# A change to a kernel

A Trainium2 kernel in raw Bass. Each change is traced through the code before it is run; then its result is given, and at the end why.

## The inputs

From the reference program:

~~~python
kernel_name = 'mk_gnn_preln_d2_gnn_r32_39b532'
~~~

The reference program's inputs, by name, type and shape:

~~~text
x: float32 [50000, 256]
src: int32 [25000]
dst: int32 [25000]
edge_attr_10: float32 [25000, 10]
edge_attr_4: float32 [25000, 4]
L0_gnn_w_00_0: float32 [64, 64]
L0_gnn_w_11_0: float32 [64, 64]
L0_gnn_w_01_1: float32 [64, 64]
L0_gnn_w_10_1: float32 [64, 64]
L0_gnn_fc_w1: float32 [10, 64]
L0_gnn_fc_w2: float32 [64, 1]
L1_gnn_W: float32 [8, 256, 32]
L1_gnn_a: float32 [8, 64]
~~~

## The kernel

This version passes the check below. Parts that the changes do not touch are left out, as marked.

~~~python
from contextlib import ExitStack
import numpy as np
import concourse.bass as bass
from concourse import mybir
P = 128
NODES, EDGES, FEAT = 50000, 25000, 256
MUL = 64
HEADS, HID = 8, 32
HIDDEN = 64
TILES = -(-EDGES // P)
EPAD = TILES * P
G = 4
NG = TILES // G
HALF = TILES // 2
GE = G * P
UW = 4 * P
HW = HID + 1
FW = HEADS * HW
# ... lines 19 to 21 left out
TINY = 1.0e-30
SLOPE = 0.2
LEN_IN = 10
# ... lines 25 to 28 left out
D = 5
DK = 4
R3 = 3
# ... lines 32 to 38 stand in the diff
BATCH = 3
BATCHES = -(-NG // BATCH)
KEEP = G * FEAT + GE
LAG = 3 * G
CHUNKS = (NG + 1) // 2
LEN_COLS = -(-CHUNKS // 4) * GE
COPY_ROWS = 500
COPY_RUN = 5
COPY_SLOTS = 2
COPIES = NODES // COPY_ROWS
COPY_ROUNDS = COPIES // COPY_SLOTS
assert TILES % G == 0 and COPY_ROWS % COPY_RUN == 0 and COPIES * COPY_ROWS == NODES and 2 * Q * Q == EPAD
W_SCALE = float(1.0 / np.sqrt(2.0 * MUL) * 1.679177 / np.sqrt(64.0) / np.sqrt(16.0))
W_SCALE_11 = float(W_SCALE / np.sqrt(3.0))
RADIAL_SCALE = float(1.0 / np.sqrt(10.0))
# ... lines 54 to 58 left out
def wait_past(eng, sem, value):
    if value > 0:
        eng.wait_ge(sem, value)
# ... lines 62 to 64 left out
def there(g):
    return 0 <= g < NG
def edges_of(g):
    return slice(g * GE, (g + 1) * GE)
def turns_of(slot, depth):
    return len(range(slot, NG, depth))
def by_edge(table, g):
# ... lines 72 to 77 stand in the diff
    act.add_instruction(mybir.InstLoadActFuncSet(name=nc.get_next_instruction_name(), act_func_set_id=EXP_LN_SET, ins=[], outs=[]))
class Shared:
    pass
def load_lens(eng, sh, lens, done):
    by_group = lens.rearrange("r (g e) -> r g e", e=GE)
    for h in range(2):
        for b in range(4):
            groups = by_group[:, h * CHUNKS + b:min((h + 1) * CHUNKS, NG):4]
            into = sh.lens[32 * b + h * LEN_IN:32 * b + (h + 1) * LEN_IN].rearrange("r (k e) -> r k e", e=GE)
            eng.dma_start(into[:, 0:groups.shape[1]], groups).then_inc(done, 16)
def load_rows(eng, sh, padded, done):
    for k in range(3):
        eng.dma_start(sh.seen[:, k], padded[k:k + EPAD].rearrange("(h q p) -> q h p", h=2, p=P)).then_inc(done, 16)
# ... lines 91 to 103 left out
def order_edges(nc, io, sh):
    PARTS = 4
    PART = EPAD // PARTS
    with ExitStack() as ctx:
# ... lines 108 to 139 left out
        ctx.enter_context(nc.allow_non_contiguous_dma(reason="single columns of the records, where edges are unsorted"))
# ... lines 141 to 237 left out
        def _(dve):
            steps = [0]
            def chain(ins):
                steps[0] += 1
                ins.then_inc(dve_step, 1)
                dve.wait_ge(dve_step, steps[0])
# ... lines 244 to 289 left out
        self.shift = sb("shift", [P, depth, G])
# ... lines 291 to 294 left out
        self.rstd = sb("rstd", [P, kept, G])
# ... lines 296 to 303 left out
def statistics(dve, ln, g, rows, mean_read):
    q = g % ln.depth
    for u in range(G):
        last = dve.bn_stats(ln.parts[:, q, u], rows[:, u])
# ... lines 308 to 311 left out
    for u in range(G):
        last = dve.bn_aggr(ln.mean_var[:, q, u], ln.parts[:, q, u])
# ... lines 314 to 319 left out
def guess_inverse_std(act, ln, g, eps):
    q = g % ln.depth
    act.wait_ge(ln.mean_done, g + 1)
    wait_past(act, ln.guess_ready, g)
    act.activation(ln.log_var[:], ln.mean_var[:, q, :, 1], ACT.Ln, bias=eps[:]).then_inc(ln.log_done, 1)
    act.wait_ge(ln.log_done, g + 1)
    wait_past(act, ln.rstd_ready, g - ln.depth + 1)
    act.activation(ln.guess[:, q], ln.log_var[:], ACT.Exp, scale=-0.5).then_inc(ln.guess_ready, 1)
def inverse_std(dve, ln, g):
# ... lines 329 to 331 left out
    dve.scalar_tensor_tensor(ln.factor[:], ln.mean_var[:, q, :, 1], EPS, ln.guess[:, q], ALU.add, ALU.mult).then_inc(ln.newton_step, 1)
# ... lines 333 to 335 left out
    dve.scalar_tensor_tensor(ln.rstd[:, g % ln.kept], ln.factor[:], 1.5, ln.guess[:, q], ALU.add, ALU.mult).then_inc(ln.rstd_ready, 1)
def shift_by_mean(dve, ln, g):
    q = g % ln.depth
    dve.wait_ge(ln.rstd_ready, g + 1)
    dve.scalar_tensor_tensor(ln.shift[:, q], ln.mean_var[:, q, :, 0], -1.0, ln.rstd[:, g % ln.kept], ALU.mult, ALU.mult).then_inc(ln.shift_ready, 1)
def layers(nc, io, sh):
    with ExitStack() as ctx, ExitStack() as early:
        def tensor(stack, name, shape, dt=F32):
            return stack.enter_context(nc.sbuf_tensor(name, shape, dt))
        sem = lambda name: ctx.enter_context(nc.semaphore(name))
        sems = lambda name, n: [sem(f"{name}{s}") for s in range(n)]
        ps = sh.psum
        rows = tensor(ctx, "rows", [P, D, G, FEAT])
        keep = tensor(ctx, "keep", [P, D, KEEP])
# ... lines 350 to 357 stand in the diff
        scaled = tensor(ctx, "scaled", [P, G, 4])
        starts = tensor(ctx, "starts", [Q, 2])
        delta = tensor(ctx, "delta", [Q, 2, Q + 1])
        rank = tensor(ctx, "rank", [P, Q])
        matched = tensor(ctx, "matched", [P, G, Q])
# ... lines 363 to 365 left out
        rstd_less = tensor(ctx, "rstd_less", [P, TILES])
        scale = tensor(ctx, "scale", [P, TILES])
        src_next = tensor(ctx, "src_next", [P, TILES])
# ... lines 369 to 380 stand in the diff
                                          for k in range(4)]
        src_f = tensor(early, "src_f", [HALF, 2, P])
        group_f = tensor(early, "group_f", [1, NG])
        masks = tensor(early, "masks", [HALF, 2, 2, P])
        ends = tensor(early, "ends", [HALF, 2, P])
        continued = tensor(early, "continued", [HALF, 2, 1])
        carried = tensor(early, "carried", [HALF, 2, P])
        same_cols = tensor(early, "same_cols", [P, TILES])
        wprod = tensor(early, "wprod", [P, HEADS, HID])
        early.close()
        run_max = tensor(ctx, "run_max", [P, R3, GE])
# ... lines 392 to 403 left out
        node_rows = tensor(ctx, "node_rows", [P, 1, FEAT])
        node_turned = tensor(ctx, "node_turned", [P, 2, P])
# ... lines 406 to 408 left out
        hidden_done = sem("hidden_done")
# ... lines 410 to 420 left out
        zh_kept = sems("zh_kept", 2)
# ... lines 422 to 425 left out
        sum_done = sem("sum_done")
        sum_out = sem("sum_out")
        msg_done = sem("msg_done")
        msg_out = sem("msg_out")
        z_done = sem("z_done")
        zturn_done = sem("zturn_done")
# ... lines 432 to 434 left out
        ranks_ready = sem("ranks_ready")
# ... lines 436 to 439 left out
        found_step = sem("found_step")
        from_ready = sem("from_ready")
        scale_ready = sem("scale_ready")
        node_in = sem("node_in")
        node_looked_up = sem("node_looked_up")
        node_found = sem("node_found")
        node_turn_done = sem("node_turn_done")
        node_turn_out = sem("node_turn_out")
# ... lines 448 to 473 left out
        def _(sp):
            def copy(k):
                slot = k % COPY_SLOTS
                wait_past(sp, sh.copied[slot], 16 * (k // COPY_SLOTS))
                some = slice(k * COPY_ROWS, (k + 1) * COPY_ROWS)
                sp.dma_start(io.nodes[some].rearrange("(a b) c -> a (b c)", b=COPY_RUN),
                             io.x[some].rearrange("(a b) c -> a (b c)", b=COPY_RUN)).then_inc(sh.copied[slot], 16)
            def load_masks(j):
                q = j % R3
                wait_past(sp, run_max_done, j - R3 + 1)
                sp.dma_start(scan_mask[:, q], io.masks[:, edges_of(j)].partition_broadcast(SK)).then_inc(masks_in[q], 16)
            def load_kept(j):
                slot = j % D
                if j < D:
                    sp.wait_ge(stored[slot], 16 * turns_of(slot, D))
                    sp.wait_ge(normz.relu_done, NG * G)
# ... lines 490 to 494 left out
            def keep_rows(g):
                sp.wait_ge(norm0.relu_done, (g + 1) * G)
                sp.dma_start(by_edge(io.h_rows, g), rows[:, g % D]).then_inc(rows_kept[g % D], 16)
            def keep_target(g):
                sp.wait_ge(z_done, g + 1)
                sp.wait_ge(prod_ready, g + 1)
# ... lines 501 to 513 stand in the diff
                    sp.wait_ge(msg_done, NG * G)
                else:
                    sp.wait_ge(total_done, (b - 1) * BATCH * G)
                sp.dma_start(sh.from_prev[P - 1:P, b % 2, 0:groups * GE],
                             io.carried[b * BATCH * GE:(b * BATCH + groups) * GE].unsqueeze(0)).then_inc(carried_in[b % 2], 16)
            sp.wait_ge(rows_made, 1)
            sp.dma_start(io.carried.rearrange("(h q p) -> q h p", h=2, p=P), carried[:]).then_inc(rows_stored, 16)
# ... lines 521 to 531 stand in the diff
                if there(g - 5):
# ... lines 533 to 553 stand in the diff
                    load_masks(j + 2)
        @block.gpsimd
        def _(pool):
# ... lines 557 to 561 left out
            def scatter(g, u):
                t = g * G + u
                pool.indirect_dma_start(io.nodes, bass.IndirectOffsetOnAxis(ap=sh.end_rows[:, t:t + 1], axis=0),
                                        target[g % D][:, u], None, bounds_check=bound, oob_is_err=False).then_inc(out_scattered[g % D], 16)
# ... lines 566 to 571 left out
            for g in range(NG):
# ... lines 573 to 575 left out
                if g >= D:
                    wait_past(pool, stored[g % D], 16 * (g // D))
                    wait_past(pool, normz.relu_done, (g - D + 1) * G)
                for u in range(G):
                    gather(target, io.x, sh.own_rows, g, u, own_in)
                    if there(g + 4):
# ... lines 582 to 585 left out
            for slot in range(2):
                pool.wait_ge(zh_kept[slot], 16 * turns_of(slot, 2))
            for g in range(4):
                pool.wait_ge(from_ready, g + 1)
                for u in range(G):
                    gather(by_slot, io.h_rows, from_rows, g, u, rows_in)
                if g == 0:
# ... lines 593 to 606 stand in the diff
                            pool.wait_ge(result_ready, 2 * (j - 4) + u // 2 + 1)
                        scatter(j - 4, u)
# ... lines 609 to 611 left out
        def _(dve):
            done = [0]
            def chain(ins):
                done[0] += 1
                ins.then_inc(dve_step, 1)
                dve.wait_ge(dve_step, done[0])
# ... lines 618 to 651 left out
            def ranks():
# ... lines 653 to 655 left out
                last, value = prod[0:Q, 1, 0:2, 0:2 * Q], prod[0:Q, 1, 2:4, 0:2 * Q]
# ... lines 657 to 675 left out
            def products(g):
# ... lines 677 to 705 left out
            def targets(g):
                slot = g % D
                dve.wait_ge(msg_out, (g + 1) * G)
                dve.wait_ge(own_in[slot], 16 * G * (g // D + 1))
                dve.tensor_tensor(target[slot], target[slot], msg[:, g % 2], ALU.add).then_inc(z_done, 1)
                dve.wait_ge(z_done, g + 1)
                statistics(dve, normz, g, target[slot], normz.shift_ready)
            def target_bias(g):
                wait_past(dve, normz.relu_done, (g - R3 + 1) * G)
                inverse_std(dve, normz, g)
                shift_by_mean(dve, normz, g)
            def scores_out(g):
                dve.wait_ge(scored, (g + 1) * G)
                dve.tensor_tensor(sh.scores[:, NB + g * G:NB + (g + 1) * G],
                                  ps[:, 6 + g % 2, 0:G * HEADS].rearrange("p (u h) -> p u h", u=G),
                                  sh.not_end[:, g * G:(g + 1) * G].unsqueeze(2).broadcast_to([P, G, HEADS]), ALU.add).then_inc(score_out, 1)
            def source_stats(g):
                slot = g % D
                dve.wait_ge(rows_in[slot], 16 * G * (g // D + 1))
                statistics(dve, norm0, g, rows[:, slot], norm0.rstd_ready)
                minus_mean(dve, norm0, g)
            def mark_steps(n, cols):
                q = n % 3
                dve.wait_ge(src_row_in[q], 16 * (n // 3 + 1))
                wait_past(dve, looked_up, n - 1)
                for h in range(2):
                    last = dve.tensor_scalar(steps[:, n % 2, h, 0:cols], src_row[:, q, 0:cols], starts[:, h:h + 1], None, ALU.is_ge)
                last.then_inc(steps_ready, 1)
            def find_rows(j, bank):
                some = slice(j * G, (j + 1) * G)
# ... lines 736 to 741 stand in the diff
                                                    accum_out=place_in[:, u:u + 1])
                last.then_inc(matches_done, 1)
                dve.wait_ge(matches_done, j + 1)
                wait_past(dve, from_ready, j)
                dve.tensor_tensor(found_at[:], by_tile[:, :, Q], place_in[:], ALU.add).then_inc(found_step, 1)
                dve.scalar_tensor_tensor(missed[:], place_in[:], 0.0, rstd_less[:, some], ALU.is_equal, ALU.mult).then_inc(found_step, 1)
                dve.wait_ge(found_step, j * 2 + 1)
                dve.tensor_tensor(from_rows[:, some], found_at[:], sh.edge[:, some], ALU.max).then_inc(from_ready, 1)
                dve.wait_ge(found_step, j * 2 + 2)
# ... lines 751 to 758 stand in the diff
            def maxima(j):
                q = j % R3
                dve.wait_ge(scores_in, j + 1)
                dve.wait_ge(masks_in[q], 16 * (j // R3 + 1))
                if j == 0:
                    before = -BIG
                else:
                    dve.wait_ge(run_max_done, j)
                    before = run_max[0:HEADS, (j - 1) % R3, GE - 1:GE]
                dve.tensor_tensor_scan(ps[0:HEADS, 6], scan_mask[0:HEADS, q, 0], ps[0:HEADS, 6], before,
                                       ALU.add, ALU.max).then_inc(max_done, 1)
# ... lines 770 to 773 left out
                dve.tensor_tensor_scan(run_max[0:SK, q, ::-1], scan_mask[:, q, 1, ::-1], ps[0:SK, 6, ::-1],
                                       sh.after[:, j:j + 1], ALU.add, ALU.max).then_inc(run_max_done, 1)
# ... lines 776 to 795 left out
            def rescale(j):
                dve.wait_ge(total_out, j * G)
                dve.tensor_tensor(carry[:], weighted[:, j % 2, G, :, HID:HW].broadcast_to([P, HEADS, HW]),
                                  total[:, (j - 1) % R3, G - 1], ALU.mult).then_inc(carry_ready, 1)
            def quotients(j):
# ... lines 801 to 803 left out
                dve.reciprocal(inv[:], total[:, j % R3, :, :, HID]).then_inc(result_step, 1)
                dve.wait_ge(result_step, j * 3 + 1)
                for h in range(2):
                    two = slice(2 * h, 2 * h + 2)
                    dve.tensor_tensor(shared_out[:, two].rearrange("p g (h d) -> p g h d", h=HEADS), total[:, j % R3, two, :, 0:HID],
                                      inv[:, two].unsqueeze(3).broadcast_to([P, 2, HEADS, HID]), ALU.mult).then_inc(result_step, 1)
                dve.wait_ge(kept_in[slot], 16 * (j // D + 1))
                for h in range(2):
                    two = slice(2 * h, 2 * h + 2)
                    dve.wait_ge(result_step, j * 3 + 2 + h)
                    dve.tensor_tensor(target[slot][:, two], target[slot][:, two], shared_out[:, two], ALU.add).then_inc(result_ready, 1)
            columns()
            row_marks()
            source_stats(0)
            source_stats(1)
# ... lines 819 to 825 stand in the diff
                    target_bias(g - 3)
                if there(g + 2):
                    source_stats(g + 2)
                if there(g - 2):
# ... lines 830 to 850 stand in the diff
            dve.tensor_copy(sh.after[S2:SK, 0:NG - 1], ps[S2:SK, 7, 1:NG]).then_inc(next_ready, 1)
            for j in range(NG + 3):
                if there(j - 1):
                    logits(j - 1)
                if there(j):
# ... lines 856 to 866 stand in the diff
        @block.tensor
        def _(pe):
            def hidden_chunk(c):
                b, k = c % 4, c // 4
                both = c + CHUNKS < NG
                some = slice(32 * b, 32 * b + (2 if both else 1) * LEN_IN)
                n = (2 if both else 1) * HIDDEN
                wait_past(pe, hidden_done, c - 3)
                pe.matmul(ps[0:n, c % 4], sh.fc1[some, 0:n], sh.lens[some, k * GE:(k + 1) * GE],
                          start=True, stop=True).then_inc(hidden_in, 1)
            def factors(c):
                both = c + CHUNKS < NG
                n = (2 if both else 1) * HIDDEN
                h = 2 if both else 1
                pe.wait_ge(hidden_done, c + 1)
                wait_past(pe, factor_out, c)
                if c >= 2:
# ... lines 884 to 890 stand in the diff
                if u == 0:
                    pe.wait_ge(prod_ready, g + 1)
                wait_past(pe, sum_out, k - 1)
                for c in range(UW // P):
                    last = pe.matmul(ps[:, u % 2, tile_cols(c)], prod[:, g % 2, u, tile_cols(c)],
                                     sel[g % D][:, u], start=(c == 0), stop=True, skip_group_check=True)
                last.then_inc(sum_done, 1)
            def messages(g, u):
                k = g * G + u
                out = ps[:, 4 + u % 2, 0:FEAT]
                vec = out[:, MUL:FEAT].rearrange("p (o m) -> p m o", m=3)
                pe.wait_ge(sum_out, k + 1)
                wait_past(pe, msg_out, k - 1)
                if k == 1:
                    pe.wait_ge(factor_out, 2)
                if u == 3:
                    pe.wait_ge(factor_out, min(g + 3, CHUNKS))
                pe.matmul(out[:, 0:MUL], summed[:, u % 2, tile_cols(0)], sh.w_a[:], start=True, stop=False, skip_group_check=True)
                for m in range(3):
                    last = pe.matmul(vec[:, m], summed[:, u % 2, tile_cols(1 + m)], sh.w_b[:], start=False, stop=(k == 0), skip_group_check=True)
                if k:
                    b = g // BATCH
                    if u == 0 and g % BATCH == 0 or k == 1:
                        pe.wait_ge(carried_in[b % 2], 16 * (b // 2 + 1))
                    pe.wait_ge(msg_out, k)
                    before = msg[:, g % 2, u - 1] if u else msg[:, (g + 1) % 2, G - 1]
                    at = g % BATCH * GE + u * P
                    last = pe.matmul(out, sh.from_prev[:, b % 2, at:at + P], before, start=False, stop=True, skip_group_check=True)
                last.then_inc(msg_done, 1)
            def turn_target(k):
# ... lines 921 to 927 stand in the diff
                pe.wait_ge(zturn_out, k + 1)
                if u == 0:
                    wait_past(pe, score_out, g - 1)
                for c in range(2):
                    last = pe.matmul(ps[:, 6 + g % 2, u * HEADS:(u + 1) * HEADS], zturned[:, k % R3, c], sh.w_dst[:, c, S2:SK],
                                     start=(c == 0), stop=(c == 1))
                last.then_inc(scored, 1)
# ... lines 935 to 942 stand in the diff
                        last = pe.matmul(ps[0:w, bank, u * (Q + 1):(u + 1) * (Q + 1)], steps[:, n % 2, h, u * P:u * P + w],
                                         delta[:, h], start=(h == 0), stop=(h == 1))
                if (tiles[-1] + 1) * P >= cols:
                    last.then_inc(looked_up, 1)
# ... lines 947 to 949 left out
            for c in range(CHUNKS):
                hidden_chunk(c)
                if c == 9:
                    pe.wait_ge(sh.made, 7)
                    pe.wait_ge(ends_made, 1)
                    for h in range(2):
                        last = pe.transpose(ps[:, 6, h * HALF:(h + 1) * HALF], ends[:, h], sh.ident[0:HALF, 0:HALF])
                    last.then_inc(ends_turned, 1)
                if c in (12, 13):
                    factors(c - 12)
# ... lines 960 to 991 stand in the diff
            def score_nodes():
                pe.wait_ge(node_turn_out, 1)
                pe.wait_ge(score_out, NG)
                for c in range(2):
                    last = pe.matmul(ps[0:SK, 7, 0:NG], sh.w_dst[:, c], node_turned[:, c, 0:NG], start=(c == 0), stop=(c == 1))
                last.then_inc(node_scored, 1)
            def turn(j, u):
# ... lines 999 to 1001 left out
                for c in range(2):
                    last = pe.transpose(ps[:, u % 2, tile_cols(c)], rows[:, j % D, u, tile_cols(c)], sh.ident[:])
                last.then_inc(turn_done, 1)
            def project(j, u):
# ... lines 1006 to 1008 left out
                for c in range(2):
                    last = pe.matmul(ps[:, 2 + u % 2, 0:FW], turned[:, u % 2, c], sh.w_c[:, c].rearrange("p h d -> p (h d)"),
                                     start=(c == 0), stop=(c == 1))
                last.then_inc(wh_done, 1)
            def place_scores(j):
                pe.wait_ge(run_max_done, j)
                for u in range(G):
                    t = j * G + u
                    last = pe.transpose(ps[0:SK, 6, tile_cols(u)], sh.scores[:, t:t + NB + 1].rearrange("p t h -> p (t h)"), sh.ident[:])
            def turn_score(j, u):
                pe.wait_ge(wh_out, j * G + u + 1)
                last = pe.transpose(ps[0:HEADS, 6, tile_cols(u)], wh[:, j % R3, u, :, HID], sh.ident[:])
                if u == G - 1:
                    last.then_inc(scores_in, 1)
            def turn_maxima(j):
# ... lines 1024 to 1030 left out
                for k, block in enumerate(blocks):
                    last = pe.transpose(ps[:, 7, k * SK:(k + 1) * SK], block, sh.ident[0:SK, 0:SK])
# ... lines 1033 to 1044 left out
            def add_carried(j, u):
# ... lines 1046 to 1057 left out
                at = j % BATCH * GE + u * P
                pe.matmul(ps[:, 4 + u % 2, 0:FW], sh.from_prev[:, b % 2, at:at + P], before,
                          start=False, stop=True).then_inc(total_done, 1)
            def group(j):
# ... lines 1062 to 1067 left out
                for u in range(G):
# ... lines 1069 to 1073 left out
                    if u == 2 and looks:
                        wait_past(pe, tops_out, j)
                        pe.wait_ge(next_ready, 1)
                        look_up(nth_lookup(j + AHEAD), GE, 7, range(0, 2))
                    if u == 3 and looks:
                        look_up(nth_lookup(j + AHEAD), GE, 7, range(2, G))
                    if sums:
                        add_carried(j - 2, u)
                if turns:
# ... lines 1083 to 1085 left out
                    place_scores(j + 1)
                    turn_score(j + 1, 0)
# ... lines 1088 to 1098 stand in the diff
                    turn(0, u + 1)
                project(0, u)
                if u == 0:
                    turn_nodes()
                if u == 1:
                    score_nodes()
# ... lines 1105 to 1110 stand in the diff
        def _(act):
# ... lines 1112 to 1118 stand in the diff
                act.activation(sh.factors[:, 0:h, c].rearrange("p h u -> p u h"),
                               ps[:, 5, FEAT:FEAT + 2 * G].rearrange("p (u h) -> p u h", h=2)[:, :, 0:h], ACT.Copy).then_inc(factor_out, 1)
            def sums_out(g, u):
                k = g * G + u
                act.wait_ge(sum_done, k + 1)
                wait_past(act, msg_done, k - 1)
                act.activation(summed[:, u % 2], ps[:, u % 2], ACT.Copy).then_inc(sum_out, 1)
            def message_out(g, u):
                if u == 0:
                    wait_past(act, z_done, g - 1)
                act.wait_ge(msg_done, g * G + u + 1)
                act.activation(msg[:, g % 2, u], ps[:, 4 + u % 2, 0:FEAT], ACT.Copy).then_inc(msg_out, 1)
            def target_relu(k):
# ... lines 1132 to 1140 stand in the diff
                act.wait_ge(zturn_done, k + 1)
                act.activation(zturned[:, k % R3], ps[:, 2 + k % 2, 0:FEAT].rearrange("p (c e) -> p c e", c=2),
                               ACT.Copy).then_inc(zturn_out, 1)
            def source_relu(g, u):
                if u == 0:
                    act.wait_ge(norm0.shift_ready, g + 1)
                act.activation(rows[:, g % D, u], rows[:, g % D, u], ACT.Relu,
                               bias=norm0.shift[:, g % D, u:u + 1]).then_inc(norm0.relu_done, 1)
            def load_carried(b):
                groups = min(BATCH, NG - b * BATCH)
                wait_past(act, msg_done, (b - 1) * BATCH * G)
                act.dma_start(sh.from_prev[P - 1:P, b % 2, 0:groups * GE],
                              io.carried[b * BATCH * GE:(b * BATCH + groups) * GE].unsqueeze(0)).then_inc(carried_in[b % 2], 16)
# ... lines 1154 to 1161 left out
            guess_inverse_std(act, norm0, 0, sh.eps)
            for c in range(14, CHUNKS):
# ... lines 1164 to 1167 left out
            guess_inverse_std(act, norm0, 1, sh.eps)
            act.wait_ge(rows_stored, 64)
# ... lines 1170 to 1198 stand in the diff
                wait_past(act, wh_done, k - 1)
                act.activation(turned[:, u % 2].rearrange("p c e -> p (c e)"), ps[:, u % 2, 0:2 * P], ACT.Copy).then_inc(turn_out, 1)
            def projected(j, u):
                if u == 0:
                    act.wait_ge(scale_ready, j + 1)
                    wait_past(act, weighted_ready, 2 * (j - R3 + 1))
                    wait_past(act, scores_in, j - R3 + 1)
                act.wait_ge(wh_done, j * G + u + 1)
                act.activation(wh[:, j % R3, u].rearrange("p h d -> p (h d)"), ps[:, 2 + u % 2, 0:FW], ACT.Copy,
                               scale=scale[:, j * G + u:j * G + u + 1]).then_inc(wh_out, 1)
            def totals_out(j, u):
                if u == 0:
                    wait_past(act, result_ready, 2 * (j - R3 + 1))
                act.wait_ge(total_done, j * G + u + 1)
                act.activation(total[:, j % R3, u].rearrange("p h d -> p (h d)"), ps[:, 4 + u % 2, 0:FW], ACT.Copy,
                               bias=TINY).then_inc(total_out, 1)
# ... lines 1215 to 1241 left out
            for u in range(G):
                if u == 0:
                    rows_out(0, 0)
                if u < G - 1:
                    rows_out(0, u + 1)
                projected(0, u)
                if u == 1:
                    act.wait_ge(node_turn_done, 1)
                    act.activation(node_turned[:, :, 0:NG], ps[:, 5, 0:2 * NG].rearrange("p (c e) -> p c e", c=2), ACT.Copy).then_inc(node_turn_out, 1)
            for j in range(NG + 2):
                group(j)
INPUTS = (("x", (NODES, FEAT), F32), ("src", (EPAD,), I32), ("dst", (EPAD + 2,), I32),
          ("src_cols", (P, TILES), I32), ("own_cols", (P, TILES), I32), ("nxt_cols", (P, TILES), I32),
          ("attr", (P, TILES, 4), F32),
          ("lens", (P, LEN_COLS), F32), ("attr_rows", (EPAD, 4), F32), ("lens_rows", (EPAD, LEN_IN), F32), ("w_a", (P, MUL), F32), ("w_b", (P, MUL), F32),
          ("fc_w1", (P, 2 * HIDDEN), F32), ("fc_w2", (P, 2), F32), ("w_c", (P, 2, HEADS, HW), F32),
          ("a", (P, HEADS, 2 * HID), F32))
def build(nc):
    io, sh = Shared(), Shared()
    (io.x, io.src, io.dst, io.src_cols, io.own_cols, io.nxt_cols, io.attr, io.lens, io.attr_rows, io.lens_rows, io.w_a, io.w_b,
     io.fc_w1, io.fc_w2, io.w_c, io.a) = [nc.dram_tensor(name, shape, dt, kind="ExternalInput").ap() for name, shape, dt in INPUTS]
    io.nodes = nc.dram_tensor("nodes", (NODES, FEAT), F32, kind="ExternalOutput").ap()
    work = lambda name, shape, dt=F32: nc.dram_tensor(name, shape, dt, kind="Internal").ap()
    io.h_rows = work("h_rows", (2 * EPAD, FEAT))
    io.keep = work("kept_rows", (NG, P, KEEP))
    io.masks = work("mask_rows", (2, EPAD))
    io.carried = work("carried_rows", (EPAD,))
    io.src_rows = work("src_rows", (EPAD + NG,))
    io.table = work("edge_table", (EPAD, RECORD), I32)
    io.dst_w = work("dst_work", (EPAD + 2,), I32)
    io.lens_w = work("lens_work", (LEN_IN, EPAD))
    with ExitStack() as ctx:
        sb = lambda name, shape, dt=F32: ctx.enter_context(nc.sbuf_tensor(name, shape, dt))
        sem = lambda name: ctx.enter_context(nc.semaphore(name))
        sh.psum = ctx.enter_context(nc.psum_tensor("psum", [P, 8, 512], F32))
        sh.copied = [sem(f"nodes_copied{s}") for s in range(COPY_SLOTS)]
        sh.rows_seen = sem("rows_seen")
        sh.cols_in = sem("cols_in")
        sh.ranked_in = sem("ranked_in")
        sh.nodes_seen = sem("nodes_seen")
        sh.attr_in = sem("attr_in")
        sh.lens_in = sem("lens_in")
        sh.fc_in = sem("fc_in")
        sh.weights_in = sem("weights_in")
        sh.made = sem("made")
        sh.cleared = sem("cleared")
        sh.iota_i = sb("iota_i", [P, P], I32)
        sh.iota = sb("iota", [P, P])
        sh.place_i = sb("place_i", [HALF, 2, P], I32)
        sh.ident = sb("ident", [P, P])
        sh.seen = sb("seen", [HALF, 3, 2, P], I32)
        sh.src_seen = sb("src_seen", [HALF, 2, P], I32)
        sh.group_row = sb("group_row", [1, NG], I32)
        sh.group_node = sb("group_node", [NG, 1], I32)
        sh.edge = sb("edge", [P, TILES], I32)
        sh.rank_i = sb("rank_i", [P, Q], I32)
        sh.src_cols = sb("src_cols_sb", [P, TILES], I32)
        sh.own_cols = sb("own_cols_sb", [P, TILES], I32)
        sh.nxt_cols = sb("nxt_cols_sb", [P, TILES], I32)
        sh.own_rows = sb("own_rows", [P, TILES], I32)
        sh.end_rows = sb("end_rows", [P, TILES], I32)
        sh.end_cols = sb("end_cols", [P, TILES])
        sh.attr = sb("attr_sb", [P, TILES, 4])
        sh.factors = sb("factors", [P, 2, CHUNKS, G])
        sh.lens = sb("lens_sb", [P, LEN_COLS])
        sh.fc1 = sb("fc1", [P, 2 * HIDDEN])
        sh.fc2 = sb("fc2", [P, 2])
        sh.w_a = sb("w_a_sb", [P, MUL])
        sh.w_b = sb("w_b_sb", [P, MUL])
        sh.w_c = sb("w_c_sb", [P, 2, HEADS, HW])
        sh.w_dst = sb("w_dst_sb", [P, 2, SK])
        sh.a_all = sb("a_all", [P, HEADS, 2 * HID])
        sh.from_prev = sb("from_prev", [P, 2, BATCH * GE])
        sh.after = sb("after", [SK, NG])
        sh.eps = sb("eps", [P, 1])
        sh.not_end = sb("not_end", [P, TILES])
        sh.scores = sb("scores", [P, NB + TILES, HEADS])
        sh.ranked = (sh.scores[0:Q, 2 * NB:2 * NB + Q].rearrange("p t h -> p (t h)").bitcast(I32)
                     .rearrange("q (a k h e) -> q a k h e", a=2, k=2, h=2))
        order_edges(nc, io, sh)
        layers(nc, io, sh)
def layout(x, src, dst, edge_attr_10, edge_attr_4, L0_gnn_w_00_0, L0_gnn_w_11_0, L0_gnn_w_01_1, L0_gnn_w_10_1,
# ... lines 1324 to 1329 left out
    lens = np.zeros((P, LEN_COLS), lens_rows.dtype)
    fc_w1 = np.zeros((P, 2 * HIDDEN), L0_gnn_fc_w1.dtype)
    fc_w2 = np.zeros((P, 2), L0_gnn_fc_w2.dtype)
    for c in range(CHUNKS):
        for h in range(2):
            g = h * CHUNKS + c
            if g < NG:
                at = 32 * (c % 4) + h * LEN_IN
# ... lines 1338 to 1370 left out
~~~

## The check

Each version is built for the chip and then run in the instruction-level simulator with its race detector on. The run must end, and the outputs must be finite and agree with the reference within bounds. A version can fail by a data race, a semaphore race, a deadlock, NaN or inf, wrong values, a read of memory that it has not written, or a refusal by the build. The simulator fills memory that was never written with NaN and refuses most reads of bytes that still belong to an earlier tile.

## Change 1, to the kernel above

~~~diff
--- before.py
+++ after.py
@@ -32,7 +32,8 @@
 Q = 112
 RANKED = float(1 << 16)
 AHEAD = 6
-NODE_ROW = AHEAD
+NODE_ROW = 2
+LATE_COPIES = 8
 S2 = 32
 SK = S2 + HEADS
 NB = SK // HEADS - 1
@@ -72,6 +73,8 @@
     return table[edges_of(g)].rearrange("(u p) f -> p u f", p=P)
 def nth_lookup(j):
     return j if j < NODE_ROW else j + 1
+def group_looked_up(n):
+    return n if n < NODE_ROW else n - 1
 def tile_cols(u):
     return slice(u * P, (u + 1) * P)
 def load_exp_and_ln(nc, act):
@@ -350,8 +353,9 @@
         target = [keep[:, s, 0:G * FEAT].rearrange("p (u f) -> p u f", u=G) for s in range(D)]
         sel = [keep[:, s, G * FEAT:KEEP].rearrange("p (u e) -> p u e", u=G) for s in range(D)]
         msg = sh.lens[:, 0:2 * G * FEAT].rearrange("p (q u f) -> p q u f", q=2, u=G)
-        steps = sh.lens[0:Q, 0:4 * GE].rearrange("p (b h e) -> p b h e", b=2, h=2)
         src_row = sh.lens[0:Q, 4 * GE:7 * GE].rearrange("p (b e) -> p b e", b=3)
+        lent = tensor(ctx, "lent", [P, 2, 2, GE])
+        steps = lent[0:Q]
         norm0 = Norm(ctx, nc, "norm0", D, NG)
         normz = Norm(ctx, nc, "normz", R3, R3)
         radial = tensor(ctx, "radial", [P, G])
@@ -369,12 +373,14 @@
         from_rows = tensor(ctx, "from_rows", [P, TILES], I32)
         node_next = tensor(ctx, "node_next", [NG, 1])
         node_at = tensor(ctx, "node_at", [NG, 1], I32)
-        hidden = tensor(early, "hidden", [P, CHUNKS, GE])
+        more_hidden = tensor(early, "hidden", [P, CHUNKS - 4, GE])
+        hidden_of = lambda c: lent[:, c // 2, c % 2] if c < 4 else more_hidden[:, c - 4]
         by_part = tensor(early, "by_part", [P, G, MUL, 3])
         prod = tensor(early, "prod", [P, 2, G, UW])
         summed = tensor(early, "summed", [P, 2, UW])
         zh = tensor(early, "zh", [P, 2, G, FEAT])
         zturned = tensor(early, "zturned", [P, R3, 2, P])
+        zh_of = lambda g: zh[:, g % 2] if g < NG - 2 else prod[:, 1, :, (NG - 1 - g) * FEAT:(NG - g) * FEAT]
         spare = prod[0:HALF, 0].rearrange("p u c -> p (u c)")
         seen_f = spare[:, 0:6 * P].rearrange("p (k h e) -> p k h e", k=3, h=2)
         is_first, is_last, place, work = [spare[:, (6 + 2 * k) * P:(8 + 2 * k) * P].rearrange("p (h e) -> p h e", h=2)
@@ -501,13 +507,16 @@
                 sp.dma_start(io.keep[g], keep[:, g % D]).then_inc(stored[g % D], 16)
             def keep_normed(g):
                 sp.wait_ge(normz.relu_done, (g + 1) * G)
-                sp.dma_start(by_edge(io.h_rows, NG + g), zh[:, g % 2]).then_inc(zh_kept[g % 2], 16)
+                sp.dma_start(by_edge(io.h_rows, NG + g), zh_of(g)).then_inc(zh_kept[g % 2], 16)
             def load_src_row(n, of):
                 q = n % 3
                 wait_past(sp, steps_ready, n - 2)
                 sp.dma_start(src_row[:, q, 0:of.shape[0]], of.partition_broadcast(Q)).then_inc(src_row_in[q], 16)
-            def load_src(j):
-                load_src_row(nth_lookup(j), io.src_rows[edges_of(j)])
+            def load_src(n):
+                if n == NODE_ROW:
+                    load_src_row(n, io.src_rows[EPAD:EPAD + NG])
+                else:
+                    load_src_row(n, io.src_rows[edges_of(group_looked_up(n))])
             def load_carried(b):
                 groups = min(BATCH, NG - b * BATCH)
                 if b < 2:
@@ -521,11 +530,10 @@
             sp.dma_start(io.masks.rearrange("k (h q p) -> q k h p", h=2, p=P), masks[:]).then_inc(rows_stored, 16)
             sp.dma_start(io.src_rows[0:EPAD].rearrange("(h q p) -> q h p", h=2, p=P), src_f[:]).then_inc(rows_stored, 16)
             sp.dma_start(io.src_rows[EPAD:EPAD + NG].unsqueeze(0), group_f[:]).then_inc(rows_stored, 16)
-            for g in range(NG + 5):
-                if there(g):
-                    keep_rows(g)
+            for g in range(NG):
+                keep_rows(g)
                 for k in (2 * g, 2 * g + 1):
-                    if k < COPIES:
+                    if k < COPIES - LATE_COPIES:
                         copy(k)
                 if there(g - 2):
                     keep_target(g - 2)
@@ -533,21 +541,28 @@
                     keep_normed(g - 5)
                 if g == CHUNKS:
                     sp.wait_ge(factor_out, CHUNKS)
-                    for j in range(3):
-                        load_src(j)
-            for j in range(3, AHEAD):
-                load_src(j)
-            load_src_row(NODE_ROW, io.src_rows[EPAD:EPAD + NG])
-            for j in range(AHEAD, AHEAD + 2):
-                load_src(j)
+                    for n in range(3):
+                        load_src(n)
+            keep_normed(NG - 5)
+            keep_target(NG - 2)
+            keep_normed(NG - 4)
+            load_src(3)
+            keep_normed(NG - 3)
+            keep_target(NG - 1)
+            keep_normed(NG - 2)
+            keep_normed(NG - 1)
+            for n in range(4, AHEAD + 3):
+                load_src(n)
             for j in range(3):
                 load_masks(j)
             for b in range(2):
                 load_carried(b)
+            for k in range(COPIES - LATE_COPIES, COPIES):
+                copy(k)
             for j in range(NG):
                 load_kept(j)
                 if there(j + AHEAD + 2):
-                    load_src(j + AHEAD + 2)
+                    load_src(nth_lookup(j + AHEAD + 2))
                 if j % BATCH == 0 and 2 <= j // BATCH + 1 < BATCHES and j >= BATCH:
                     load_carried(j // BATCH + 1)
                 if j >= 1 and there(j + 2):
@@ -593,14 +608,15 @@
                     pool.wait_ge(node_found, 1)
                     pool.indirect_dma_start(node_rows[0:NG, 0], None, io.h_rows,
                                             bass.IndirectOffsetOnAxis(ap=node_at[0:NG, 0:1], axis=0)).then_inc(node_in, 16)
-            for copied in sh.copied:
-                pool.wait_ge(copied, 16 * COPY_ROUNDS)
             for j in range(NG + 4):
                 if there(j + 4):
                     wait_past(pool, turn_done, j * G)
                     pool.wait_ge(from_ready, j + 5)
                     for u in range(G):
                         gather(by_slot, io.h_rows, from_rows, j + 4, u, rows_in)
+                if j == 4:
+                    for copied in sh.copied:
+                        pool.wait_ge(copied, 16 * COPY_ROUNDS)
                 if there(j - 4):
                     for u in range(G):
                         if u % 2 == 0:
@@ -736,6 +752,8 @@
                 by_tile = ps[:, bank, 0:G * (Q + 1)].rearrange("p (u e) -> p u e", u=G)
                 dve.wait_ge(looked_up, nth_lookup(j) + 1)
                 wait_past(dve, scale_ready, j)
+                if nth_lookup(j) == NODE_ROW + 1:
+                    dve.wait_ge(node_found, 1)
                 for u in range(G):
                     t = j * G + u
                     last = dve.scalar_tensor_tensor(matched[:, u], by_tile[:, u, 0:Q], src_next[:, t:t + 1], rank[:], ALU.is_equal, ALU.mult,
@@ -751,8 +769,8 @@
                 dve.tensor_scalar(scale[:, some], missed[:], 1.0, None, ALU.add).then_inc(scale_ready, 1)
             def find_nodes(bank):
                 dve.wait_ge(looked_up, NODE_ROW + 1)
-                dve.wait_ge(from_ready, AHEAD)
-                dve.wait_ge(scale_ready, AHEAD)
+                dve.wait_ge(from_ready, NODE_ROW)
+                dve.wait_ge(scale_ready, NODE_ROW)
                 chain(dve.scalar_tensor_tensor(matched[0:NG, 0], ps[0:NG, bank, 0:Q], node_next[:], rank[0:NG], ALU.is_equal, ALU.mult,
                                                accum_out=place_in[0:NG, 0:1]))
                 dve.tensor_tensor(node_at[:], ps[0:NG, bank, Q:Q + 1], place_in[0:NG, 0:1], ALU.add).then_inc(node_found, 1)
@@ -819,7 +837,7 @@
             weights()
             dve.wait_ge(ends_turned, 1)
             chain(dve.tensor_copy(sh.end_cols[:], ps[:, 6, 0:TILES]))
-            for g in range(NG + 6):
+            for g in range(NG):
                 if there(g - 6):
                     scores_out(g - 6)
                 if there(g - 3):
@@ -830,21 +848,36 @@
                     targets(g - 2)
                 if g == 0:
                     ranks()
-                if there(g):
-                    products(g)
+                products(g)
                 if g == NG - 2:
                     dve.memset(run_max[:], 0.0).then_inc(zeroed, 1)
                     dve.memset(carry[:], 0.0).then_inc(zeroed, 1)
-                if g == NG:
-                    chain(dve.tensor_scalar(rstd_less[:], norm0.rstd[:].rearrange("p g u -> p (g u)"), -1.0, None, ALU.add))
-                if g == NG + 2:
-                    mark_steps(0, GE)
-                    for j in range(1, AHEAD):
-                        mark_steps(j, GE)
-                        find_rows(j - 1, (j - 1) % 2)
-                    mark_steps(NODE_ROW, NG)
-                    find_rows(AHEAD - 1, (AHEAD - 1) % 2)
-                    find_nodes(NODE_ROW % 2)
+            scores_out(NG - 6)
+            target_bias(NG - 3)
+            targets(NG - 2)
+            chain(dve.tensor_scalar(rstd_less[:], norm0.rstd[:].rearrange("p g u -> p (g u)"), -1.0, None, ALU.add))
+            mark_steps(0, GE)
+            mark_steps(1, GE)
+            scores_out(NG - 5)
+            target_bias(NG - 2)
+            targets(NG - 1)
+            scores_out(NG - 4)
+            target_bias(NG - 1)
+            find_rows(0, 4)
+            mark_steps(NODE_ROW, NG)
+            find_rows(1, 5)
+            mark_steps(3, GE)
+            find_nodes(4)
+            mark_steps(4, GE)
+            scores_out(NG - 3)
+            find_rows(2, 5)
+            mark_steps(5, GE)
+            find_rows(3, 4)
+            mark_steps(6, GE)
+            scores_out(NG - 2)
+            find_rows(4, 5)
+            scores_out(NG - 1)
+            find_rows(5, 4)
             dve.wait_ge(zeroed, 2)
             mark_steps(nth_lookup(AHEAD), GE)
             dve.wait_ge(node_scored, 1)
@@ -856,11 +889,13 @@
                     maxima(j)
                 if there(j - 1):
                     weigh(j - 1)
+                if j >= NG - 1 and there(j - 1):
+                    rescale(j - 1)
                 if there(j - 3):
                     quotients(j - 3)
                 if there(j + AHEAD):
                     find_rows(j + AHEAD, 7)
-                if there(j - 1) and j > 1:
+                if 1 < j < NG - 1:
                     rescale(j - 1)
                 if there(j + AHEAD + 1):
                     mark_steps(nth_lookup(j + AHEAD + 1), GE)
@@ -884,7 +919,7 @@
                     pe.wait_ge(msg_out, (c - 2) * G + 2)
                 for u in range(G):
                     at = FEAT + 2 * u
-                    last = pe.matmul(ps[:, 5, at:at + h], hidden[0:n, c, tile_cols(u)], sh.fc2[0:n, 0:h], start=True, stop=True)
+                    last = pe.matmul(ps[:, 5, at:at + h], hidden_of(c)[0:n, tile_cols(u)], sh.fc2[0:n, 0:h], start=True, stop=True)
                 last.then_inc(factor_in, 1)
             def sum_runs(g, u):
                 k = g * G + u
@@ -921,7 +956,7 @@
                 pe.wait_ge(normz.relu_done, k + 1)
                 wait_past(pe, zturn_out, k - 1)
                 for c in range(2):
-                    last = pe.transpose(ps[:, 2 + k % 2, tile_cols(c)], zh[:, k // G % 2, k % G, tile_cols(c)], sh.ident[:])
+                    last = pe.transpose(ps[:, 2 + k % 2, tile_cols(c)], zh_of(k // G)[:, k % G, tile_cols(c)], sh.ident[:])
                 last.then_inc(zturn_done, 1)
             def score_target(k):
                 g, u = k // G, k % G
@@ -935,8 +970,10 @@
             def look_up(n, cols, bank, tiles=range(G)):
                 if tiles[0] == 0:
                     pe.wait_ge(steps_ready, n + 1)
-                    if 2 <= n <= NODE_ROW:
-                        pe.wait_ge(found_step, (n - 2) * 2 + 2)
+                    if n - 2 == NODE_ROW:
+                        pe.wait_ge(node_found, 1)
+                    elif 2 <= n <= AHEAD:
+                        pe.wait_ge(found_step, group_looked_up(n - 2) * 2 + 2)
                 for u in tiles:
                     w = min(P, cols - u * P)
                     for h in range(2):
@@ -960,32 +997,50 @@
             pe.wait_ge(weights_ready, 1)
             pe.wait_ge(hidden_done, CHUNKS)
             sum_runs(0, 0)
-            for g in range(NG + 4):
+            for g in range(NG):
                 for u in range(G):
                     k = g * G + u - LAG
-                    if there(g):
-                        if u < G - 1:
-                            sum_runs(g, u + 1)
-                        elif there(g + 1):
-                            sum_runs(g + 1, 0)
-                        messages(g, u)
+                    if u < G - 1:
+                        sum_runs(g, u + 1)
+                    elif there(g + 1):
+                        sum_runs(g + 1, 0)
+                    messages(g, u)
                     if u == 2 and g + 2 < CHUNKS:
                         factors(g + 2)
-                    if 0 <= k - 1 < TILES:
+                    if k >= 1:
                         turn_target(k - 1)
-                    if 0 <= k - 3 < TILES:
+                    if k >= 3:
                         score_target(k - 3)
-                    if u == 0 and g == NG + 2:
-                        pe.wait_ge(sum_out, NG * G)
-                        pe.wait_ge(ranks_ready, 1)
-                        for n in range(3):
-                            look_up(n, GE, n % 2)
-                    if u == 1 and g == NG + 2:
-                        for n in range(3, AHEAD):
-                            look_up(n, GE, n % 2)
-                        look_up(NODE_ROW, NG, NODE_ROW % 2, range(1))
+            turned_to = TILES - LAG - 1
+            for k in range(turned_to, turned_to + 4):
+                turn_target(k)
+                score_target(k - 2)
+            pe.wait_ge(msg_out, NG * G)
+            pe.wait_ge(ranks_ready, 1)
+            look_up(0, GE, 4)
+            for k in range(turned_to + 4, turned_to + 6):
+                turn_target(k)
+                score_target(k - 2)
+            look_up(1, GE, 5)
+            for k in range(turned_to + 6, TILES - G):
+                turn_target(k)
+                score_target(k - 2)
+            look_up(NODE_ROW, NG, 4, range(1))
+            for k in range(TILES - G, TILES - 2):
+                turn_target(k)
+                score_target(k - 2)
+            look_up(3, GE, 5)
+            for k in range(TILES - 2, TILES):
+                turn_target(k)
+                score_target(k - 2)
+            look_up(4, GE, 4)
+            for k in range(TILES - 2, TILES):
+                score_target(k)
+            look_up(5, GE, 5)
+            look_up(6, GE, 4)
             def turn_nodes():
                 pe.wait_ge(node_in, 16)
+                pe.wait_ge(found_step, 2 * (AHEAD - 1))
                 for c in range(2):
                     last = pe.transpose(ps[:, 5, c * NG:(c + 1) * NG], node_rows[0:NG, 0, tile_cols(c)], sh.ident[0:NG, 0:NG])
                 last.then_inc(node_turn_done, 1)
@@ -1088,11 +1143,9 @@
                     turn_score(j + 1, 1)
                 if there(j):
                     turn_maxima(j)
-            pe.wait_ge(msg_out, NG * G)
+            pe.wait_ge(sum_out, NG * G)
             pe.wait_ge(zturn_out, NG * G)
             pe.wait_ge(zeroed, 2)
-            pe.wait_ge(found_step, 2 * AHEAD)
-            pe.wait_ge(node_found, 1)
             turn(0, 0)
             for u in range(G):
                 if u < G - 1:
@@ -1105,6 +1158,8 @@
             place_scores(0)
             turn_score(0, 0)
             turn_score(0, 1)
+            pe.wait_ge(found_step, 2 * AHEAD)
+            pe.wait_ge(node_found, 1)
             for j in range(NG + 2):
                 group(j)
         @block.scalar
@@ -1112,7 +1167,7 @@
             def silu(c):
                 n = (2 if c + CHUNKS < NG else 1) * HIDDEN
                 act.wait_ge(hidden_in, c + 1)
-                act.activation(hidden[0:n, c], ps[0:n, c % 4], ACT.Silu, scale=RADIAL_SCALE).then_inc(hidden_done, 1)
+                act.activation(hidden_of(c)[0:n], ps[0:n, c % 4], ACT.Silu, scale=RADIAL_SCALE).then_inc(hidden_done, 1)
             def factors_out(c):
                 h = 2 if c + CHUNKS < NG else 1
                 act.wait_ge(factor_in, c + 1)
@@ -1132,9 +1187,13 @@
                 g, u = k // G, k % G
                 if u == 0:
                     act.wait_ge(normz.shift_ready, g + 1)
-                    wait_past(act, zh_kept[g % 2], 16 * (g // 2))
-                wait_past(act, zturn_done, k - 2 * G + 1)
-                act.activation(zh[:, g % 2, u], target[g % D][:, u], ACT.Relu, bias=normz.shift[:, g % R3, u:u + 1],
+                    if g < NG - 2:
+                        wait_past(act, zh_kept[g % 2], 16 * (g // 2))
+                    else:
+                        act.wait_ge(sum_done, (NG - 1) * G)
+                if g < NG - 2:
+                    wait_past(act, zturn_done, k - 2 * G + 1)
+                act.activation(zh_of(g)[:, u], target[g % D][:, u], ACT.Relu, bias=normz.shift[:, g % R3, u:u + 1],
                                scale=normz.rstd[:, g % R3, u:u + 1]).then_inc(normz.relu_done, 1)
             def target_turned(k):
                 wait_past(act, scored, k - R3 + 1)
@@ -1170,29 +1229,44 @@
             for b in range(2):
                 load_carried(b)
             sums_out(0, 0)
-            for g in range(NG + 4):
+            for g in range(NG):
                 for u in range(G):
                     k = g * G + u - LAG
-                    if there(g):
-                        if u < G - 1:
-                            sums_out(g, u + 1)
-                        elif there(g + 1):
-                            sums_out(g + 1, 0)
-                        message_out(g, u)
+                    if u < G - 1:
+                        sums_out(g, u + 1)
+                    elif there(g + 1):
+                        sums_out(g + 1, 0)
+                    message_out(g, u)
                     if u == 2 and g + 2 < CHUNKS:
                         factors_out(g + 2)
-                    if 0 <= k < TILES:
+                    if g == NG - 1:
+                        for more in range(max(2 * u - 1, 0), 2 * u + 1):
+                            target_relu(TILES - LAG - G + more)
+                    elif k >= 0:
                         target_relu(k)
-                    if 0 <= k - 2 < TILES:
+                    if k >= 2:
                         target_turned(k - 2)
                     if there(g + 2):
                         source_relu(g + 2, u)
                     if u == 1 and there(g + 2):
                         guess_inverse_std(act, norm0, g + 2, sh.eps)
-                    if u == 2 and there(g - 1):
+                    if u == (2 if g < NG - 1 else 1) and there(g - 1):
                         guess_inverse_std(act, normz, g - 1, sh.eps)
                     if u == 3 and g % BATCH == 1 and 2 <= g // BATCH + 1 < BATCHES:
                         load_carried(g // BATCH + 1)
+            to_turn = TILES - LAG - 2
+            target_relu(TILES - 2 * G - 1)
+            for u in range(G):
+                target_relu(TILES - 2 * G + u)
+                if u < G - 1:
+                    target_turned(to_turn + u)
+            guess_inverse_std(act, normz, NG - 1, sh.eps)
+            target_turned(to_turn + 3)
+            target_turned(to_turn + 4)
+            for u in range(G):
+                target_relu(TILES - G + u)
+            for k in range(to_turn + 5, TILES):
+                target_turned(k)
             def rows_out(j, u):
                 k = j * G + u
                 act.wait_ge(turn_done, k + 1)
~~~

### Trace

1. Inventory, in diff order.
 - Constants: NODE_ROW 6→2, LATE_COPIES=8, new `group_looked_up`.
 - `steps` moves from `sh.lens` to a new `lent` [128,2,2,512] (8192 B). `hidden` chunks 0..3 live in `lent`, the other 21 in the shortened early tensor. `zh_of` puts groups 47 and 48 in `prod[:,1]`.
 - SP: `keep_normed`, `load_src` by lookup number, unrolled tail, copies 92..99 moved late.
 - Pool: the `copied` wait moves to j==4.
 - DVE: `find_rows` gains a `node_found` wait, `find_nodes` has new counts, the tail is unrolled with banks 4/5, late `rescale` moves before `quotients`.
 - PE: `hidden_of`, `zh_of`, `look_up` waits, tail unrolled, `turn_nodes` wait, two waits moved after the prologue.
 - ACT: `silu`, `target_relu` waits, tail order.

2. Numbers: TILES=196, NG=49, GE=512, CHUNKS=25, LAG=12, COPIES=100, COPY_ROUNDS=50.

3. Copies. The loop issues 0..91 and the tail 92..99, so each slot gets 50. Pool waits for 800 at j==4, and the first scatter is `scatter(0)` at j==4, after it. The earlier trips only gather. Closed.

4. `lent`. Does `mark_steps(0)` overwrite hidden chunks still being read? It waits `src_row_in[0]`, and SP issued that load after `sp.wait_ge(factor_out, CHUNKS)`, so every factors matmul is done. `hidden_of(c)` gives [128,512], later sliced [0:n] and by tile. The old alias of `steps` with `msg` is gone.

5. `zh_of(47)`, `zh_of(48)`. They are `prod[:,1,:,256:512]` and `[0:256]`, both [128,4,256]. The last reader of `prod[:,1]` as a product is group 47. `act.wait_ge(sum_done, (NG - 1) * G)` is 192, which covers all of group 47. Group 48 uses `prod[:,0]`. Dropping the `zturn_done` and `zh_kept` waits is sound because the storage is fresh.

6. `zh_kept` now may have DMAs 45 and 47 in flight together. Can a wait be met by a mixture? The ACT waits stop at g=46 (slot 0, 368), before 46 or 48 can be issued. g=45 waits 352 on slot 1, before 45 is issued. Pool waits the full totals, 400 and 384. No partial wait remains.

7. ACT numbering. Trip g=47 ends at relu 179. At g=48, u=0..3 do 180; 181,182; 183,184; 185,186. The tail does 187, 188..191, 192..195. Turned: 178..181 in g=48, then 182,183,184, then 185,186, then 187..195. Each appears once, in order.
 PE turns end at 182 in the loop; `turned_to`=183, then 183..186, 187..188, 189..191, 192..193, 194..195. Scores run 181..193 with them, then 194,195. Complete.

8. Deadlock in the tail.
 - ACT relu 184 needs shift 47: `target_bias(46)`, which needs guess 46 (ACT g=47, u=2) and hence `targets(46)`. That is in DVE trip 48, before `products(48)`.
 - Guess 47 (ACT g=48, u=1) needs `targets(47)`. This needs msg_out 192, hence `sum_runs(48,0)` and `products(48)`, already past on DVE.
 - `scores_out(44)` needs scored 180: PE g=48, u=2, needing turned 179 at ACT u=1.
 - Relu 188 needs `target_bias(47)`, after that. PE turn 184 needs turned 182, issued after relu 188. `targets(48)` needs msg_out 196, reached by the loops.
 - `scores_out(45)` needs score 183, PE k=185, relus to 185. `target_bias(48)` needs guess 48, which ACT issues after relu 191, and relu_done 184.
 - Relus 192..195 then follow, with turned 185,186 supplied by PE before look_up(0). No cycle.

9. SP. `keep_normed(44)` (relu_done 180) precedes relu 184's `zh_kept` wait. `load_src(3)` needs steps_ready 1. `keep_normed(48)` needs relu 195, which needs no lookup. Loads 4..8 then wait steps_ready 2..6, and each n overwrites slot n-3, already marked.
 DVE `mark_steps(4)` is after `target_bias(48)`, so SP reaches its load. `scores_out(46)` comes after it, and PE score 192, between look_up(3) and look_up(4), waits for score_out 47. DVE needs only look_up(2) and scored 188 for that. Closed.

10. Lookups and banks. n=0,2,4,6 go to bank 4, n=1,3,5 to bank 5. Readers: rows 0→n0/bank 4, 1→n1/5, nodes→n2/4, 2→n3/5, 3→n4/4, 4→n5/5, 5→n6/4, all matching the DVE calls.
 Reuse waits: n=2 found_step 2; n=3 4; n=4 `node_found`; n=5 6; n=6 8. Each names the prior reader of its bank. The width is 452 of 512 columns. PE waits msg_out 196 first, so banks 4/5 are free of messages. `mark_steps(n)` waits looked_up n-1, covering the `steps` slot. `place_in` and `matched` between nodes and row 2 are closed by the new `node_found` wait.

11. PE now turns and projects before found_step 12. Those use banks 0..3, guarded by sum_out and zturn_out 196. `turn_nodes` uses bank 5 and waits found_step 10, i.e. `find_rows(4, 5)` done. Bank 4 totals start in `group`, after found_step 12. `score_nodes` in bank 7 waits score_out 49, which also frees bank 6.

12. Aliasing of early and late tensors. `lent` is allocated before the early stack, so late tensors shift up 8192 B against `prod`. Relative to the common base, hidden ends at 43008, by_part 46080, `prod[:,1]` spans 54272..62464, summed ends at 66560.
 Does a late tensor land there too early? `run_max` sits at 0..6144. `carry` and `scan_mask` are written early, but their declarations are left out. Later writers (`turned`, `wh`, `total`) sit behind PE's zturn_out wait, and their input rows come from Pool gathers behind complete `zh_kept`; the PE wait on those rows is unseen.

13. `node_rows` is gathered after `zh_kept` and `node_found`. PE turns 192 to 195 of `zh_of(48)` are not ordered before it in the printed lines. It matters only if `node_rows` lies under 62464. The tensors inferable before it (run_max 6144, scan_mask 12288, wh and total 12672 each, weighted about 10560, shared_out 4096, turned 2048, carry 1056, plus smaller ones) come to about 62 to 64 KB, probably over `summed`, whose readers are done. The left-out lines decide; no fault is shown.

14. `rescale`: 2..47 late, 48 and 49 early, each once. At j=48 it needs total_out 188, whose ACT wait is result_ready 88; 90 are done. At j=49 total_out 192 needs 90, and 92 are done. Closed.

15. Space: +8192 permanent, −8192 early. The early stack (over 77 KB) appears to remain the larger, so the peak is unchanged.

16. Weighing: no printed line gives a fault. The riskiest new access is the relu of groups 47/48 into `prod[:,1]`, closed by `act.wait_ge(sum_done, (NG - 1) * G)`. The remaining risk is a race through the shifted late tensors. A pass is forecast.

Verdict before the run: it passes the check (chance of passing: 77 in 100).

### Result

The version passed the check. It also gave the right result on a Trainium2 chip.

## Why change 1 passed

A near version failed with a data race:

~~~text
RaceCondition: Single-core race (core 0)
WRITE(zh) without proper synchronization with prior op READ(zh) that updates zh_kept1 to 368, but this WRITE only waited on zh_kept1 >= 352. The prior op is SDMA packets on HWDGE queue of SP (qSPDynamicHW) engines 0,1,2,3,4,5,6,7,8,9,10,11,12,13,14,15 (#257 on engine 0).
Prior Instruction I-868 :  SP DMACopy wait:S[normz_relu_done]>=184 out=[dt.float32@h_rows_set+12320768:[[256, 128], [32768, 4], [1, 256]]] in=[dt.float32@zh_set+1024:[[2048, 128], [256, 4], [1, 256]]] queue=qSPDynamicHW mode=Copy oob_is_err=True cce_op=AluOpType.bypass single_packet=False ant_dge_precooked=True  update:S[zh_kept1]+=16
[cut]
~~~

From that version to this one:

~~~diff
--- before.py
+++ after.py
@@ -1041,6 +1041,7 @@
             def turn_nodes():
                 pe.wait_ge(node_in, 16)
+                pe.wait_ge(found_step, 2 * (AHEAD - 1))
                 for c in range(2):
-                    last = pe.transpose(ps[:, 1, FEAT + c * NG:FEAT + (c + 1) * NG], node_rows[0:NG, 0, tile_cols(c)], sh.ident[0:NG, 0:NG])
+                    last = pe.transpose(ps[:, 5, c * NG:(c + 1) * NG], node_rows[0:NG, 0, tile_cols(c)], sh.ident[0:NG, 0:NG])
                 last.then_inc(node_turn_done, 1)
             def score_nodes():
@@ -1239,5 +1240,8 @@
                     if u == 2 and g + 2 < CHUNKS:
                         factors_out(g + 2)
-                    if k >= 0:
+                    if g == NG - 1:
+                        for more in range(max(2 * u - 1, 0), 2 * u + 1):
+                            target_relu(TILES - LAG - G + more)
+                    elif k >= 0:
                         target_relu(k)
                     if k >= 2:
@@ -1251,8 +1255,6 @@
                     if u == 3 and g % BATCH == 1 and 2 <= g // BATCH + 1 < BATCHES:
                         load_carried(g // BATCH + 1)
-                    if g == NG - 1 and u >= 2:
-                        target_relu(TILES - 3 * G + 2 * (u - 2))
-                        target_relu(TILES - 3 * G + 2 * (u - 2) + 1)
             to_turn = TILES - LAG - 2
+            target_relu(TILES - 2 * G - 1)
             for u in range(G):
                 target_relu(TILES - 2 * G + u)
@@ -1320,5 +1322,5 @@
                 if u == 1:
                     act.wait_ge(node_turn_done, 1)
-                    act.activation(node_turned[:, :, 0:NG], ps[:, 1, FEAT:FEAT + 2 * NG].rearrange("p (c e) -> p c e", c=2), ACT.Copy).then_inc(node_turn_out, 1)
+                    act.activation(node_turned[:, :, 0:NG], ps[:, 5, 0:2 * NG].rearrange("p (c e) -> p c e", c=2), ACT.Copy).then_inc(node_turn_out, 1)
             for j in range(NG + 2):
                 group(j)
~~~

The delicate place is the relu order in ACT's last trip, because `normz.relu_done` only counts. `keep_normed(45)` waits for `(g + 1) * G` = 184 and takes that to mean relus 0..183. That holds only if the first 184 relus that ACT issues are exactly 0..183, which ascending order ensures. Here `for more in range(max(2 * u - 1, 0), 2 * u + 1):` gives 180; 181, 182; 183, 184; 185, 186. `target_relu(TILES - 2 * G - 1)` then adds 187.

The near version ran `target_relu(k)` and, for `u >= 2`, two more relus from `TILES - 3 * G` = 184. Its order was 180, 181, 182, 184, 185, 183, 186, 187. Relu 184 therefore brought the count to 184 while 183, group 45's last tile, was still unwritten. I-868, `wait:S[normz_relu_done]>=184`, could read `zh[:, 1]` while relu 183 wrote it. That write had waited only at its group's u = 0, for `16 * (45 // 2)` = 352; I-868 raises `zh_kept1` to 368. The message does not print the writing instruction, but only relu 183 fits: relus 180 to 182 are within the count that I-868 waits for, group 46 writes `zh[:, 0]`, and groups 47 and 48 write `prod`.

The deciding rule comes from the code: where each tile's instruction adds one and the wait is for just as many as there are tiles, the count stands for particular tiles only while the increments that make it up are exactly those tiles' own. The message confirms it.

The trace in hindsight. The forecast was right. Step 7 holds the deciding fact, since it lists the relus as "180; 181,182; 183,184; 185,186", then 187, "Each appears once, in order". It did not say that `keep_normed` depends on that order. Step 6's 368, 352, 400 and 384 recount correctly.

Step 16 called the `prod[:,1]` storage the riskiest access; its wait, 192, is correct, but the near version broke on the relu order.

Steps 12 and 13 rested on left-out declarations, and step 15's "appears" was a guess. The pass settles for the simulator that no flagged race came from the shifted late tensors, and that the kernel fits. The chip run gave the right result.

To carry over. When a change moves or doubles up instructions that increment one counting semaphore, list their order by tile number and check that each waiter's threshold still means exactly the tiles it reads.
